# A change to a kernel

A Trainium2 kernel in raw Bass for eight cores. Each change is traced through the code before it is run; then its result is given, and at the end why.

## The inputs

From the reference program:

~~~python
kernel_name = 'mk_prb_d1_jaxref_1024_b3e958'
def setup_inputs(seed: int = 0):
    np.random.seed(seed)
    _w = jnp.asarray
    def _L0_attn_setup():
        import jax, jax.numpy as jnp
        import numpy as np
        EMBED_DIM = 1024
        NUM_HEADS = 16
        HEAD_DIM = EMBED_DIM // NUM_HEADS
        key = jax.random.key(seed)
        k1, k2, k3 = jax.random.split(key, 3)
        B, S, E = (2, 2048, EMBED_DIM)
        x = jax.random.normal(k1, (B, S, E), dtype=jnp.float32)
        w_qkv = jax.random.normal(k2, (3 * E, E), dtype=jnp.float32) * (1.0 / np.sqrt(E))
        w_out = jax.random.normal(k3, (E, E), dtype=jnp.float32) * (1.0 / np.sqrt(E))
        return {'x': x, 'w_qkv': w_qkv, 'w_out': w_out}
    _L0_attn_in = _L0_attn_setup()
    def _L0_ffn_setup():
        import jax, jax.numpy as jnp
        import numpy as np
        B, S, D, H, E, K = (4, 2048, 1024, 4096, 4, 2)
        key = jax.random.key(seed)
        ks = jax.random.split(key, 7)
        s1 = 1.0 / np.sqrt(D)
        s2 = 1.0 / np.sqrt(H)
        return {'x': jax.random.normal(ks[0], (B, S, D), jnp.float32), 'w1': jax.random.uniform(ks[1], (E, D, H), jnp.float32, -s1, s1), 'b1': jax.random.uniform(ks[2], (E, H), jnp.float32, -s1, s1), 'w2': jax.random.uniform(ks[3], (E, H, D), jnp.float32, -s2, s2), 'b2': jax.random.uniform(ks[4], (E, D), jnp.float32, -s2, s2), 'wr': jax.random.uniform(ks[5], (D, E), jnp.float32, -s1, s1), 'br': jax.random.uniform(ks[6], (E,), jnp.float32, -s1, s1)}
    _L0_ffn_in = _L0_ffn_setup()
    _d = {
        "L0_attn_x": _L0_attn_in["x"],
        "L0_attn_w_qkv": _L0_attn_in["w_qkv"],
        "L0_attn_w_out": _L0_attn_in["w_out"],
        "L0_ffn_w1": _L0_ffn_in["w1"],
        "L0_ffn_b1": _L0_ffn_in["b1"],
        "L0_ffn_w2": _L0_ffn_in["w2"],
        "L0_ffn_b2": _L0_ffn_in["b2"],
        "L0_ffn_wr": _L0_ffn_in["wr"],
        "L0_ffn_br": _L0_ffn_in["br"],
    }
    _x0 = _d["L0_attn_x"]
    _d["L0_attn_x"] = jax.random.normal(jax.random.fold_in(jax.random.key(seed), 1), (8, 2048, 1024), dtype=_x0.dtype)
    del _x0
    return _d
~~~

## The kernel

This version passes the check below. Parts that the changes do not touch are left out, as marked.

~~~python
import contextlib
import numpy as np
import concourse.bass as bass
import concourse.mybir as mybir
from concourse.bass_utils import run_bass_kernel_spmd
F32 = mybir.dt.float32
BF16 = mybir.dt.bfloat16
I32 = mybir.dt.int32
AF = mybir.ActivationFunctionType
ALU = mybir.AluOpType
AX = mybir.AxisListType
S = 2048
D = 1024
NE = 4
HID = 4096
NTS = 16
NDC = 8
NPAIR = 8
# ... lines 19 to 21 left out
NQT = 8
STEPS = [(hp, qt, s) for hp in range(NPAIR) for qt in range(NQT) for s in range(qt + 1)]
N_ST = len(STEPS)
PER_PAIR = N_ST // NPAIR
def is_last(i):
    return STEPS[i][2] == STEPS[i][1]
def is_first(i):
    return STEPS[i][2] == 0
def blocks_of(i):
    hp, qt, s = STEPS[i]
    return (2 * s, 256), (2 * s + 1, 128 if s == qt else 256)
def step_cost(i):
    return 0.9 if is_last(i) else 1.0
LAST_N = np.cumsum([is_last(i) for i in range(N_ST)]).tolist()
LOG_PIECES = [(ts, k, half) for ts in range(NTS) for k in range(NE) for half in range(2)]
ROUTE = ("logits", "max", "cmp", "mask", "gate", "gate2")
LATE = ("cum", "slot", "high", "low", "B01", "B234", "A0", "A1", "A2", "A3")
# ... lines 39 to 41 left out
    return (9 * (i + 1)) // 10 >= len(LOG_PIECES)
N_LOG = min(i for i in range(N_ST) if last_logit(i)) + 1
STEP_GATE2 = N_LOG + 5
STEP_LATE = N_LOG + 14
def tile_groups():
    order = []
    for ts in range(NTS):
        order.append(("v", 0, ts))
        if ts % 4 == 3:
            order += [("k", 0, ts // 4), ("q", 0, ts // 4)]
# ... lines 52 to 58 stand in the diff
            if at[0] == 0:
                order.append(todo[0])
            at[0] += 1
            n, got = n - 1, got + 1
            if at[0] == size[todo[0][0]]:
                done.add(todo.pop(0))
                at[0] = 0
                end = True
        return got, end
    def until(key):
        got = 0
        while key not in done:
# ... lines 71 to 83 stand in the diff
                if hp < 4:
                    vs = [("v", 1, ts) for ts in range(4 * hp, 4 * hp + 4)]
# ... lines 86 to 92 stand in the diff
                h2, q2, s2 = STEPS[k]
# ... lines 94 to 100 stand in the diff
        if 2 * j >= STEP_LATE + len(LATE) and n_list < NE:
            todo.insert(1 if todo and at[0] else 0, ("list", n_list))
            n_list += 1
            pops -= 16
        if hp < NPAIR - 1:
            want = max(0, int(round(tot * min(1.0, cum / (0.97 * all_)))) - pops)
# ... lines 107 to 113 stand in the diff
        else:
# ... lines 115 to 136 stand in the diff
    out, pos = [], 0
    for g in ORDER[N_FRONT:]:
        pos += SIZE[g[0]]
# ... lines 140 to 145 stand in the diff
    wqk_h = nc.dram_tensor("wqk", [NPAIR, 128, 2048], F32, kind="ExternalInput")
    wv_h = nc.dram_tensor("wv", [2, 128, 4096], F32, kind="ExternalInput")
    wo_h = nc.dram_tensor("wo", [128, 8192], F32, kind="ExternalInput")
    w1_h = nc.dram_tensor("w1", [NE, D, HID], F32, kind="ExternalInput")
    b1_h = nc.dram_tensor("b1", [NE, HID], F32, kind="ExternalInput")
    w2_h = nc.dram_tensor("w2", [NE, HID, D], F32, kind="ExternalInput")
    b2_h = nc.dram_tensor("b2", [NE, D], F32, kind="ExternalInput")
    wr_h = nc.dram_tensor("wrt", [NE, D], F32, kind="ExternalInput")
    br_h = nc.dram_tensor("br", [NE], F32, kind="ExternalInput")
    y_h = nc.dram_tensor("y", [S, D], F32, kind="ExternalOutput")
    xn_h = nc.dram_tensor("xn_tm", [S, D], BF16, kind="Internal")
    crow_h = nc.dram_tensor("crow", [NE, D], F32, kind="Internal")
    y2 = y_h.ap().rearrange("n (h d) -> (n h) d", h=2)
# ... lines 159 to 162 left out
    def small(name, shape, dt=F32):
        size = 2 if dt == BF16 else 4
        for s in shape[1:]:
            size *= s
        t = at(name, shape, dt, top[0])
        top[0] += (size + 31) // 32 * 32
# ... lines 169 to 226 left out
    assert top[0] <= SMALL, top[0]
# ... lines 228 to 236 left out
    xn_fm = at("xn_fm", [128, NDC * S], BF16, o_xn)
    v_sb = at("v_sb", [128, NTS * 1536], BF16, o_v)
    q_sb = [at(f"q{i}", [128, S], BF16, o_qk + 8192 * i) for i in range(2)]
    k_sb = [at(f"k{i}", [128, S], BF16, o_qk + 4096 + 8192 * i) for i in range(2)]
    p_sb = [at(f"p{i}", [128, 1024], BF16, o_p + 2048 * i) for i in range(4)]
    nb = [at(f"nb{i}", [128, 1024], F32, o_p + 8192 + 4096 * i) for i in range(2)]
    rcp = at("rcp", [128, 512], F32, o_p + 16384)
    b1st = at("b1st", [32, 512], F32, o_p + 16384)
    cat = at("cat", [128, NPAIR * S], BF16, o_cat)
# ... lines 246 to 258 left out
    xt = [at(f"xt{t}", [128, 1024], F32, o) for t, o in
          enumerate([o_cat + 4096 * t for t in range(8)] + [o_p + 4096 * t for t in range(4)])]
    xnb = [at(f"xnb{i}", [128, 1024], BF16, (o_g if i < 4 else o_qk) + 2048 * i) for i in range(8)]
    xl = [at(f"xl{i}", [128, 1024], F32, o) for i, o in
          enumerate((o_g, o_g + 4096, o_cat + 24576, o_cat + 28672))]
    xr = [at(f"xr{i}", [128, 1024], F32, o) for i, o in enumerate((o_wp, o_wp + 4096, o_g, o_g + 4096))]
# ... lines 265 to 269 left out
    yh = at("yh", [128, 512], F32, o_v + 34816 + 12288)
    cp = at("cp", [128, 512], F32, o_p + 16384)
    w2b = [at(f"w2b{i}", [128, 4096], BF16, o_qk + 8192 * i) for i in range(4)]
    yacc = at("yacc", [128, NT * 1024], F32, o_cat)
    xg = [at("xg0", [128, 8 * XS], BF16, o_xg), at("xg1", [128, 8 * XS], BF16, o_wv)]
    xstA = [at(f"xstA{i}", [128, 1024], BF16, o_g + 2048 * i) for i in range(3)]
    xstB = [at(f"xstB{i}", [128, 1024], BF16, o_wv + 18432 + 2048 * i) for i in range(3)]
    assert o_xg + 18432 <= nc.sbuf_top - base, (o_xg + 18432, nc.sbuf_top - base)
    SC = [nc.alloc_psum_tensor(f"SC{i}", [128, 1024], F32) for i in range(3)]
# ... lines 279 to 285 stand in the diff
    def sem(name):
        return ctx.enter_context(nc.semaphore(name))
    s_con, s_b1, s_br, s_wr = sem("consts"), sem("b1"), sem("br"), sem("wr")
    s_x, s_xl = [sem(f"x{t}") for t in range(NXT)], [sem(f"xl{b}") for b in range(4)]
    s_wv, s_wq, s_wo = [sem("wv0"), sem("wv1")], [sem("wq0"), sem("wq1")], sem("wo")
    s_b1t, s_b1c = sem("b1_transposed"), sem("b1_copied")
    s_mv, s_r = sem("mean_var"), sem("rstd")
    s_xnb, s_xs, s_tin = sem("xnb_made"), [sem(f"xn_stored{b}") for b in range(8)], sem("xn_transposed")
    s_tea = sem("xn_evicted")
    s_g, s_gev, s_gea = sem("group_done"), sem("group_evicted_dve"), sem("group_evicted_act")
    s_lx = sem("logits_of_tile")
    s_qk, s_exp, s_msk, s_av = sem("scores"), sem("exp"), sem("masked"), sem("values")
    s_nb, s_ln, s_rcp, s_cat = sem("acc_copied"), sem("log_sum"), sem("inv_sum"), sem("cat_made")
    s_dif, s_ex, s_msk2, s_lists = sem("gate_dif"), sem("gate_exp"), sem("mask2_made"), sem("list_operands")
    s_idx, s_hp, s_hps, s_hidx = sem("idx_made"), sem("half_made"), sem("half_shifted"), sem("half_idx_made")
    s_xy, s_y0 = sem("x_in_y"), [sem(f"y0_{b}") for b in range(4)]
    s_ga, s_xg, s_xz = [sem(f"gathA{t}") for t in range(3)], sem("xgA_made"), sem("xg_zeroed")
# ... lines 303 to 309 left out
    def v_pair(half, ts):
        return bass.AP(v_sb, ts * 1536 + half * 768, [[NTS * 1536, 128], [192, 4], [128, 2], [1, 64]])
    class Stage:
        def __init__(self, slot0, chunks, half):
            self.slot0, self.chunks, self.half = slot0, chunks, half
            self.n = len(chunks)
            self.at = [sum(chunks[:k]) for k in range(self.n)]
            self.py = {}
            for step in range(8):
                for t in (["h"] if half else []) + list(range(NT)):
# ... lines 320 to 349 left out
    def sp_ffn(s, st):
        f = st.half
# ... lines 352 to 365 left out
    def sp_prog(s):
        for ts in range(NTS):
# ... lines 368 to 375 left out
        s.wait_ge(s_tin, NTS)
        for b in range(8):
            s.wait_ge(s_xs[b], 32)
        for ts in range(NTS):
# ... lines 380 to 382 left out
        for ts in range(NTS):
            s.wait_ge(s_av, N_LOG + 2 * ts)
            s.dma_start(y_h.ap()[ts * 128:(ts + 1) * 128, :], x_h.ap()[ts * 128:(ts + 1) * 128, :]).then_inc(s_xy, 16)
# ... lines 386 to 388 left out
        for t in range(9):
            s.wait_ge(s_ga[t % 3], 16 * (t // 3 + 1))
            sp_rows(s, 0, t, xstA[t % 3]).then_inc(s_xg, 16)
        s.wait_ge(s_xg, 16 * 9)
        s.wait_ge(s_av, N_ST)
# ... lines 394 to 398 left out
    def pool_wqk(g, hp):
        g.dma_start(wp[hp % 2][:], wqk_h.ap()[hp]).then_inc(s_wq[hp % 2], 16)
    def pool_wv(g, i):
        g.dma_start(wv[i][:], wv_h.ap()[i]).then_inc(s_wv[i], 16)
    def pool_w1(g, step, b):
        e_, u = divmod(step, 2)
        g.dma_start(w1b[b][:].rearrange("p (dc hh) -> p dc hh", hh=512),
                    w1_h.ap()[e_, :, u * 2048 + b * 512:u * 2048 + (b + 1) * 512]
                    .rearrange("(dc p) hh -> p dc hh", p=128)).then_inc(s_w1[b], 16)
    def pool_w2(g, step, b):
        e_, u = divmod(step, 2)
# ... lines 410 to 415 left out
    def pool_expert_rows(g, st, e_, ts):
        for t in ts:
            m = rows_before(st.half, e_) + t
# ... lines 419 to 421 left out
    def pool_scatter(g, q, src, sem_):
        g.indirect_dma_start(y_h.ap(), bass.IndirectOffsetOnAxis(idx_sb[:, q:q + 1], 0), src, None,
                             compute_op=ALU.add).then_inc(sem_, 16)
    def pool_const(g, e_, t):
        q = e_ * 16 + 8 + t
        if t == 0:
            g.indirect_dma_start(y_h.ap(), bass.IndirectOffsetOnAxis(uidx[:, q:q + 1], 0), cful[0:64, :],
                                 None, compute_op=ALU.add).then_inc(s_scc, 16)
        else:
            pool_scatter(g, q, cful[:], s_scc)
    def pool_ffn(g, st):
        f = st.half
# ... lines 434 to 440 left out
        for step in range(8):
            e_, u = divmod(step, 2)
# ... lines 443 to 446 left out
            if step < 7:
                for b in range(4):
                    g.wait_ge(s_h, H0[f] + (step * 16 + 4 * b + 4) * st.n)
                    pool_w1(g, step + 1, b)
                    if f and step == 0 and b == 0:
                        for k in range(4):
                            g.wait_ge(s_y0[k], 64)
# ... lines 454 to 460 left out
            if f:
                g.wait_ge(s_yhf, e_ + 1)
                g.indirect_dma_start(y2, bass.IndirectOffsetOnAxis(hidx[:, e_:e_ + 1], 0), yh[:], None,
                                     compute_op=ALU.add).then_inc(s_sch, 16)
            for t in range(NT):
                if t == 0:
                    g.wait_ge(s_yf, (0 if f else 4) + e_ + 1)
                else:
                    g.wait_ge(s_pye, PY0[f] + st.py[(step, t)] + 1)
                pool_scatter(g, st.tile_q(e_, t), yacc[:, t * 1024:(t + 1) * 1024], s_sc)
                if f:
                    pool_const(g, e_, t)
# ... lines 473 to 478 stand in the diff
        g.memset(ceps[:], 1e-5)
        g.memset(cneg8[:], -8.0)
        g.drain()
        g.affine_select(out=ident[:], in_=ident[:], compare_op=ALU.is_equal,
                        fill=0.0, base=0, pattern=[[-1, 128]], channel_multiplier=1)
        g.affine_select(out=identb[:], in_=identb[:], compare_op=ALU.is_equal,
                        fill=0.0, base=0, pattern=[[-1, 128]], channel_multiplier=1).then_inc(s_con)
        pool_wv(g, 0)
        pool_wqk(g, 0)
# ... lines 488 to 490 left out
        g.memset(bass.AP(v_sb, 64, [[NTS * 1536, 128], [192, NTS * NPAIR], [1, 64]]), 1.0)
# ... lines 492 to 513 left out
                        compare_op=ALU.is_gt, fill=0.0, base=0,
                        pattern=[[1, 4], [-1, 4]], channel_multiplier=0)
        g.affine_select(out=tri_bf[:], in_=tri_bf[:], compare_op=ALU.is_ge, fill=0.0,
                        base=0, pattern=[[1, 128]], channel_multiplier=-1).then_inc(s_con)
        for ts in range(NTS):
            if ts == 12:
                pool_wqk(g, 1)
                pool_wv(g, 1)
            g.wait_ge(s_xnb, ts + 1)
            g.dma_start(xn_h.ap()[ts * 128:(ts + 1) * 128, :], xnb[ts % 8][:]).then_inc(s_xs[ts % 8], 16)
# ... lines 524 to 529 stand in the diff
            if i == 6 * PER_PAIR:
                g.wait_ge(s_idx, 1)
                g.dma_start(wo[:], wo_h.ap()).then_inc(s_wo, 16)
            if hp == 6 and i % 12 == 0:
                if rows:
                    g.wait_ge(s_xg, 16 * rows)
# ... lines 536 to 554 stand in the diff
            pool_ffn(g, rest)
    cursor = [0, 0]
    def pe_group_mm(t, n):
        while n > 0:
            place, dc = cursor
# ... lines 560 to 568 stand in the diff
                if kind in "kq":
                    hp, tt = gr[1:]
                    t.wait_ge(s_wq[hp % 2], 16 * (hp // 2 + 1))
                    t.wait_ge(s_tea, 4 * tt + 4)
                if kind == "v":
                    half, ts = gr[1:]
                    t.wait_ge(s_wv[half], 16)
                    t.wait_ge(s_tea, ts + 1)
                if kind == "o":
                    t.wait_ge(s_wo, 16)
                    t.wait_ge(s_cat, 28 + gr[1] // 4 + 1)
                if kind == "rank":
                    t.wait_ge(s_msk2, 1)
                if kind == "list":
                    t.wait_ge(s_lists, gr[1] + 1)
            if kind == "rank":
                t.matmul(FB[0][:, 0:64], tri[:], mask2[:], start=True, stop=True)
                t.matmul(FB[0][:, 64:128], onesq[:], mask2[:], start=True, stop=True).then_inc(s_g)
            elif kind == "list":
                e_, ts = gr[1], dc
                m = t.matmul(FB[b][:, 0:80], amat[e_][:, ts * 128:(ts + 1) * 128],
                             bmat[:, (ts * 4 + e_) * 80:(ts * 4 + e_ + 1) * 80], start=(ts == 0), stop=(ts == NTS - 1))
                if ts == NTS - 1:
                    m.then_inc(s_g)
            else:
                if kind == "v":
                    half, ts = gr[1:]
                    lhs = xn_fm[:, dc * S + ts * 128:dc * S + (ts + 1) * 128]
                    rhs = wv[half][:, dc * 512:(dc + 1) * 512]
                elif kind == "o":
                    ts, half = gr[1:]
                    lhs = cat[:, dc * S + ts * 128:dc * S + (ts + 1) * 128]
                    rhs = wo[:, dc * 1024 + half * 512:dc * 1024 + (half + 1) * 512]
                else:
                    hp, tt = gr[1:]
# ... lines 604 to 610 stand in the diff
            if cursor[1] == SIZE[kind]:
                cursor[0], cursor[1] = place + 1, 0
            n -= 1
    def pe_xn(t, ts):
        tb = SC[ts % 2]
        t.wait_ge(s_xnb, ts + 1)
        if ts >= 2:
            t.wait_ge(s_tea, ts - 1)
        for dc in range(NDC):
            m = t.matmul(tb[:, dc * 128:(dc + 1) * 128], xnb[ts % 8][:, dc * 128:(dc + 1) * 128],
                         identb[:], start=True, stop=True)
        m.then_inc(s_tin)
    def pe_scores(t, i):
        hp, qt, s = STEPS[i]
        if i >= 3:
            t.wait_ge(s_exp, i - 2)
        elif i < 2:
            t.wait_ge(s_tea, NTS)
        if is_first(i) or s % 2 == 0:
            t.wait_ge(s_gev, max(EV_DVE[PLACE[("k", hp, (2 * s + 1) // 4)]], EV_DVE[PLACE[("q", hp, qt // 2)]]))
        for u, (kb, n) in enumerate(blocks_of(i)):
            for h in range(2):
                m = t.matmul(SC[i % 3][:, h * 512 + u * 256:h * 512 + u * 256 + n],
                             k_sb[hp % 2][h * 64:h * 64 + 64, kb * 128:(kb + 1) * 128],
                             q_sb[hp % 2][h * 64:h * 64 + 64, (qt + 1) * 256 - n:(qt + 1) * 256],
                             start=True, stop=True)
        m.then_inc(s_qk)
    def pe_values(t, i):
        hp, qt, s = STEPS[i]
        if is_last(i):
            t.wait_ge(s_msk, LAST_N[i])
        else:
            t.wait_ge(s_exp, i + 1)
        g = ("v", hp // 4, 2 * s + 1)
        if on_act(g):
            t.wait_ge(s_gea, EV_ACT[PLACE[g]])
        else:
            t.wait_ge(s_gev, EV_DVE[PLACE[g]])
        if i == 0:
            prev = max(p for p in range(N_FRONT) if BANK[ORDER[p]] == 1)
            t.wait_ge(s_gea if on_act(ORDER[prev]) else s_gev,
                      (EV_ACT if on_act(ORDER[prev]) else EV_DVE)[prev])
        elif is_first(i):
            t.wait_ge(s_nb, LAST_N[i - 1])
        for u, (kb, n) in enumerate(blocks_of(i)):
            for h in range(2):
                m = t.matmul(ACC[:, h * 256 + 256 - n:h * 256 + 256],
                             v_sb[:, kb * 1536 + hp * 192 + h * 64:kb * 1536 + hp * 192 + h * 64 + 128],
                             p_sb[i % 4][:, h * 512 + u * 256:h * 512 + u * 256 + n],
                             start=(kb == 0 and h == 0), stop=(kb == 2 * qt + 1 and h == 1))
        m.then_inc(s_av)
    def pe_ffn(t, st):
        f, n = st.half, st.n
        for step in range(8):
            e_, u = divmod(step, 2)
# ... lines 666 to 671 left out
                if f:
                    t.wait_ge(s_xz, e_ + 1)
            for hc in range(16):
                b = hc // 4
                if hc % 4 == 0:
                    t.wait_ge(s_w1[b], 16 * (W0[f] + step + 1))
                for k in range(n):
                    i = (step * 16 + hc) * n + k
                    if i >= 4:
                        t.wait_ge(s_gelu, H0[f] + i - 3)
# ... lines 682 to 688 stand in the diff
                    for dc in range(NDC):
                        m = t.matmul(bank[:, 0:st.chunks[k]],
                                     w1b[b][:, dc * 512 + (hc % 4) * 128:dc * 512 + (hc % 4 + 1) * 128],
                                     xg[e_ % 2][:, dc * XS + st.at[k]:dc * XS + st.at[k] + st.chunks[k]],
                                     start=(dc == 0), stop=(dc == NDC - 1))
                    m.then_inc(s_h)
            for tt in (["h"] if f else []) + list(range(NT)):
                i = st.py[(step, tt)]
                if PY0[f] + i >= 2:
                    t.wait_ge(s_pye, PY0[f] + i - 1)
                pt = PY[i % 2]
                for hc in range(16):
                    b = hc // 4
                    if i % (NT + f) == 0:
                        t.wait_ge(s_gelu, H0[f] + (step * 16 + hc + 1) * n)
                        if hc % 4 == 0:
                            t.wait_ge(s_w2[b], 16 * (W0[f] + step + 1))
                    for half in range(2):
                        w = w2b[b][:, (hc % 4) * 1024 + half * 512:(hc % 4) * 1024 + (half + 1) * 512]
                        if tt == "h":
                            m = t.matmul(pt[half * 64:half * 64 + 64, 0:512],
                                         h_sb[:, hc * CAP + 1024:hc * CAP + 1088], w,
                                         start=(hc == 0), stop=(hc == 15))
                        else:
                            m = t.matmul(pt[:, half * 512:(half + 1) * 512],
# ... lines 714 to 716 left out
    def pe_prog(t):
        t.wait_ge(s_con, 1)
        t.wait_ge(s_b1, 16)
        for e_ in range(NE):
            m = t.transpose(PC[0:128, e_ * 32:(e_ + 1) * 32], b1st[0:32, e_ * 128:(e_ + 1) * 128],
# ... lines 722 to 725 left out
        t.wait_ge(s_b1c, 1)
        for ts in range(NTS):
            pe_group_mm(t, 8)
            if ts % 4 == 3:
                pe_group_mm(t, 8)
            if ts + 2 < NTS:
                pe_xn(t, ts + 2)
            if ts % 4 == 3:
                pe_group_mm(t, 8)
# ... lines 735 to 750 stand in the diff
        t.wait_ge(s_pye, MAIN_PY)
        with t.If(t.value_load(nmxi[0:1, 0:1]) > CAP - 1):
            pe_ffn(t, rest)
# ... lines 754 to 761 stand in the diff
                     SC[ts % 2][:, 0:1024].rearrange("p (c t) -> p c t", t=128), AF.Identity).then_inc(s_tea)
    def act_rstd(a, ts):
        a.wait_ge(s_mv, ts + 1)
        a.activation(std_a[:, ts:ts + 1], mv3[:, ts:ts + 1, 1], AF.Ln, bias=ceps[:, 0:1])
        a.drain()
        a.activation(r_a[:, ts:ts + 1], std_a[:, ts:ts + 1], AF.Exp, scale=-0.5).then_inc(s_r)
    def act_exp(a, i):
        a.wait_ge(s_qk, i + 1)
        if i >= 4:
            a.wait_ge(s_av, i - 3)
        n = 384 if is_last(i) else 512
        a.activation(p_sb[i % 4][:].rearrange("p (h c) -> p h c", h=2)[:, :, 0:n],
                     SC[i % 3][:].rearrange("p (h c) -> p h c", h=2)[:, :, 0:n],
                     AF.Exp, bias=cneg8[:, 0:1], scale=0.125).then_inc(s_exp)
    def act_inverse(a, m):
        b = nb[m % 2]
        a.wait_ge(s_nb, 2 * m + 2)
        if m >= 1:
            a.wait_ge(s_cat, m)
        a.activation(rcp[0:64, :], b[64:128, 0:512], AF.Ln)
        a.activation(rcp[64:128, :], b[0:64, 512:1024], AF.Ln).then_inc(s_ln)
        a.wait_ge(s_ln, m + 1)
        a.activation(rcp[:], rcp[:], AF.Exp, scale=-1.0).then_inc(s_rcp)
    def act_ffn(a, st):
        f, n = st.half, st.n
        for step in range(8):
            e_, u = divmod(step, 2)
# ... lines 789 to 797 left out
    def act_prog(a):
        a.wait_ge(s_con, 1)
        a.wait_ge(s_b1t, 1)
        a.activation(b1_sb[:], PC[:, 0:128], AF.Identity).then_inc(s_b1c)
        for m in range(NTS + 4):
            if m < NTS:
                act_rstd(a, m)
            if 2 <= m < NTS + 2:
                act_xn_out(a, m - 2)
            if m >= 4:
                act_v_out(a, m - 4)
        act_exp(a, 0)
        for i in range(N_ST):
            if i + 1 < N_ST:
                act_exp(a, i + 1)
# ... lines 813 to 821 stand in the diff
            act_ffn(a, rest)
    lgt3 = lgt[:].rearrange("p (t k) -> p t k", k=4)
    l_e = bass.AP(lgt, 0, [[64, 128], [4, 16], [1, 4], [0, 4]])
    l_j = bass.AP(lgt, 0, [[64, 128], [4, 16], [0, 4], [1, 4]])
    cmpa4 = cmpa[:].rearrange("p (t e j) -> p t e j", e=4, j=4)
    cmpb4 = cmpb[:].rearrange("p (t e j) -> p t e j", e=4, j=4)
    def dve_logit(v, ts, k, half):
        if half == 0:
            v.drain()
        if (k, half) == (0, 0):
            v.wait_ge(s_xl[ts % 4], 16 * (ts // 4 + 1))
        m = v.scalar_tensor_tensor(
            junk[:, half * 512:(half + 1) * 512], xl[ts % 4][:, half * 512:(half + 1) * 512], mv[:, 2 * ts:2 * ts + 1],
            wr_bc[:, k * 1024 + half * 512:k * 1024 + (half + 1) * 512], ALU.subtract, ALU.mult,
            accum_out=lraw[:, half * 64 + ts * 4 + k:half * 64 + ts * 4 + k + 1])
        if (k, half) == (NE - 1, 1):
            m.then_inc(s_lx)
    def dve_route(v, what):
        v.drain()
        if what == "logits":
            v.tensor_tensor(lgt[:], lraw[:, 0:64], lraw[:, 64:128], ALU.add)
            v.drain()
            v.tensor_tensor(lgt3, lgt3, bass.AP(r_a, 0, [[16, 128], [1, 16], [0, 4]]), ALU.mult)
            v.drain()
            v.tensor_tensor(lgt3, lgt3, bass.AP(br_bc, 0, [[4, 128], [0, 16], [1, 4]]), ALU.add)
# ... lines 847 to 851 left out
        if what == "cmp":
# ... lines 853 to 855 left out
            v.tensor_tensor(cmpb4, cmpb4, bass.AP(lowt, 0, [[16, 128], [0, 16], [4, 4], [1, 4]]), ALU.mult)
            v.drain()
            v.tensor_tensor(cmpa[:], cmpa[:], cmpb[:], ALU.add)
        if what == "mask":
            v.tensor_reduce(cnt[:], cmpa[:].rearrange("p (q j) -> p q j", j=4), AX.X, ALU.add)
            v.drain()
            v.tensor_single_scalar(mask2[:], cnt[:], 1.5, ALU.is_le).then_inc(s_msk2)
        if what == "gate":
            v.wait_ge(s_ex, 1)
            v.tensor_tensor(g2a[:], exa[:], mask2[:], ALU.mult)
            v.drain()
            v.tensor_reduce(Sa[:], g2a[:].rearrange("p (t k) -> p t k", k=4), AX.X, ALU.add)
            v.drain()
            v.reciprocal(rSa[:], Sa[:])
        if what == "gate2":
            v.tensor_tensor(agate[:].rearrange("p (t k) -> p t k", k=4), g2a[:].rearrange("p (t k) -> p t k", k=4),
                            bass.AP(rSa, 0, [[16, 128], [1, 16], [0, 4]]), ALU.mult)
# ... lines 873 to 880 left out
        if what == "cum":
# ... lines 882 to 884 left out
            for lev in range(4):
# ... lines 886 to 888 left out
                v.tensor_tensor(dst[:, d:64], src[:, d:64], src[:, 0:64 - d], ALU.add)
                v.drain()
        if what == "slot":
# ... lines 892 to 895 left out
            v.tensor_tensor(spf[:], spf[:], cumB[:], ALU.add)
            v.drain()
            v.tensor_copy(nmxi[:], nmxf[:])
            v.tensor_tensor(unf[:].rearrange("p (ts k) -> p ts k", k=4), bass.AP(tid_f, 0, [[16, 128], [1, 16], [0, 4]]),
                            bass.AP(nef, 0, [[4, 128], [0, 16], [1, 4]]), ALU.add)
# ... lines 901 to 905 left out
            v.tensor_tensor(spf[:], spf[:], mask2[:], ALU.mult)
            v.drain()
            v.tensor_tensor(posf[:], spf[:], unf[:], ALU.add)
        scr3 = scr[:].rearrange("p (q k) -> p q k", k=16)
        if what == "high":
# ... lines 911 to 913 left out
            v.tensor_reduce(high[:], scr3, AX.X, ALU.add)
        if what == "low":
            v.scalar_tensor_tensor(low[:], high[:], -128.0, posf[:], ALU.mult, ALU.add)
# ... lines 917 to 919 left out
        if what == "B01":
            v.tensor_scalar_mul(b3[:, :, 0, :], scr3, tid_f[:, 0:1])
            v.tensor_tensor(bass.AP(bmat, 16, [[5120, 128], [320, 16], [80, 4], [1, 16]]),
                            scr[:].rearrange("p (t e k) -> p t e k", e=4, k=16),
                            bass.AP(iota16, 0, [[16, 128], [1, 16], [0, 4], [0, 16]]), ALU.mult)
        if what == "B234":
            for c, g in enumerate((g1, g2, g3)):
                v.tensor_tensor(b3[:, :, 2 + c, :], scr3, bass.AP(g, 0, [[64, 128], [1, 64], [0, 16]]), ALU.mult)
# ... lines 928 to 932 left out
    def dve_lists(v):
# ... lines 934 to 937 left out
        v.scalar_tensor_tensor(f3, l3[:, :, 1, :], 128.0, l3[:, :, 0, :], ALU.mult, ALU.add)
        v.tensor_tensor(g3d, l3[:, :, 2, :], l3[:, :, 3, :], ALU.add)
        v.drain()
        v.tensor_tensor(g3d, g3d, l3[:, :, 4, :], ALU.add)
        v.tensor_copy(idx_sb[:], idx_f[:]).then_inc(s_idx)
        v.drain()
        v.tensor_scalar(omg[:], gate_sb[:], -1.0, 1.0, ALU.mult, ALU.add)
        v.tensor_copy(hpf[0:64, 0:4], f3[0:64, :, 8])
        v.tensor_copy(hpf[0:64, 4:8], g3d[0:64, :, 8]).then_inc(s_hp)
    def dve_half_lists(v):
        g3d = gate_sb[:].rearrange("p (e k) -> p e k", e=NE)
        v.tensor_scalar(not63[:], last63[:], -1.0, 1.0, ALU.mult, ALU.add)
        v.wait_ge(s_hps, 32)
        v.drain()
        v.tensor_scalar(hidx[:], hpf[:, 0:4], 2.0, upper[:, 0:1], ALU.mult, ALU.add).then_inc(s_hidx)
        v.tensor_scalar(hgate[:], hpf[:, 4:8], last63[:, 0:1], not63[:, 0:1], ALU.mult, ALU.add)
        v.tensor_scalar(g3d[:, :, 8], g3d[:, :, 8], from63[:, 0:1], None, ALU.mult)
        v.drain()
        v.tensor_scalar(homg[:], hgate[:], -1.0, 1.0, ALU.mult, ALU.add)
    def dve_group_out(v, gr):
# ... lines 958 to 964 stand in the diff
            v.tensor_copy(dst[:, tt * 512:(tt + 1) * 512], bank).then_inc(s_gev)
        elif gr[0] == "v":
            half, ts = gr[1:]
# ... lines 968 to 974 stand in the diff
            v.tensor_copy(spf[:], FB[0][:, 0:64])
            v.tensor_copy(totf[:], FB[0][:, 64:128]).then_inc(s_gev)
        else:
            v.tensor_copy(lst[:, gr[1] * 80:(gr[1] + 1) * 80], bank[:, 0:80]).then_inc(s_gev)
            if PLACE[gr] == max(PLACE[("list", e_)] for e_ in range(NE)):
                dve_lists(v)
    def dve_mask(v, i):
        v.wait_ge(s_exp, i + 1)
        d = p_sb[i % 4][:].rearrange("p (b c) -> p b c", b=4)[:, :, 0:128]
        v.tensor_tensor(d, d, bass.AP(tri_bf, 0, [[128, 128], [0, 4], [1, 128]]), ALU.mult).then_inc(s_msk)
# ... lines 985 to 999 stand in the diff
        v.wait_ge(s_py, st.py[(step, "h")] + 1)
        if step == 0:
            for b in range(4):
                v.wait_ge(s_y0[b], 64)
        if u == 0:
            v.wait_ge(s_sch, 16 * e_)
            v.wait_ge(s_b2, 16 * (e_ + 1))
            for k in range(2):
                m = v.scalar_tensor_tensor(yh[64 * k:64 * k + 64, :], pt[64 * k:64 * k + 64, 0:512],
                                           hgate[64 * k:64 * k + 64, e_:e_ + 1],
                                           b2bc[64 * k:64 * k + 64, 512 * k:512 * k + 512], ALU.mult, ALU.add)
            m.then_inc(s_pye)
        else:
            v.scalar_tensor_tensor(yh[:], pt[:, 0:512], hgate[:, e_:e_ + 1], yh[:], ALU.mult, ALU.add).then_inc(s_pye)
# ... lines 1014 to 1019 left out
    def dve_const(v, e_):
        v.wait_ge(s_cbc, 16 * (e_ + 1))
        v.wait_ge(s_scc, 16 * 8 * e_)
        v.tensor_tensor(cful[:], cbc[:], b2bc[:], ALU.add).then_inc(s_cful)
        for k in range(2):
            m = v.scalar_tensor_tensor(yh[64 * k:64 * k + 64, :], cbc[64 * k:64 * k + 64, 512 * k:512 * k + 512],
                                       homg[64 * k:64 * k + 64, e_:e_ + 1], yh[64 * k:64 * k + 64, :],
                                       ALU.mult, ALU.add)
        m.then_inc(s_yhf)
    def dve_ffn(v, st):
        f = st.half
        for step in range(8):
            e_, u = divmod(step, 2)
            if f:
                dve_half(v, st, step)
            for t in range(NT):
# ... lines 1036 to 1040 left out
                if u == 1 and t > 0:
                    v.scalar_tensor_tensor(ya, cbc[:], c1, ya, ALU.mult, ALU.add)
                    v.drain()
                v.wait_ge(s_py, i + 1)
                if u == 0 and f:
                    if t == 0:
                        v.wait_ge(s_sc, 16 * e_ * NT)
                    v.scalar_tensor_tensor(ya, pt[:], gate_sb[:, q:q + 1], b2bc[:], ALU.mult, ALU.add).then_inc(s_pye)
                elif u == 0:
# ... lines 1050 to 1052 left out
                else:
                    v.scalar_tensor_tensor(ya, pt[:], gate_sb[:, q:q + 1], ya, ALU.mult, ALU.add).then_inc(s_pye)
                    if t == 0:
# ... lines 1056 to 1060 left out
                        v.scalar_tensor_tensor(ya, cbc[:], c1, ya, ALU.mult, ALU.add).then_inc(s_yf)
# ... lines 1062 to 1070 left out
    def dve_item(v, i):
        for piece in logits_at(i):
            dve_logit(v, *piece)
        if N_LOG <= i < N_LOG + 6:
            dve_route(v, ROUTE[i - N_LOG])
        if STEP_LATE <= i < STEP_LATE + len(LATE):
            dve_route(v, LATE[i - STEP_LATE])
    def dve_prog(v):
        front = ORDER[:N_FRONT]
        for m in range(NTS + 1):
            if m < NTS:
# ... lines 1082 to 1088 left out
            if m >= 1:
# ... lines 1090 to 1094 left out
                v.tensor_scalar(xnb[ts % 8][:], xt[ts % NXT][:], mv[:, 2 * ts:2 * ts + 1], r_a[:, ts:ts + 1],
                                ALU.subtract, ALU.mult).then_inc(s_xnb)
            if m >= 8 and m % 4 == 0:
                dve_group_out(v, ("k", 0, m // 4 - 2))
                dve_group_out(v, ("q", 0, m // 4 - 2))
        for tt in (3,):
            dve_group_out(v, ("k", 0, tt))
            dve_group_out(v, ("q", 0, tt))
        v.wait_ge(s_con, 2)
        v.tensor_copy(tid_f[:], tid_i[:])
        v.tensor_copy(iota128[:], i128[:])
        v.tensor_copy(iota16[:], i128[:, 0:16])
        v.tensor_scalar(thr16[:], i128[:, 0:16], 128.0, 128.0, ALU.mult, ALU.add)
# ... lines 1108 to 1145 stand in the diff
        dve_ffn(v, main)
        v.drain()
        with v.If(v.value_load(nmxi[0:1, 0:1]) > CAP - 1):
            v.tensor_scalar(omg[:], gate_sb[:], -1.0, None, ALU.mult)
            v.drain()
            dve_ffn(v, rest)
    with nc.Block() as blk:
        blk.sync(sp_prog)
        blk.gpsimd(pool_prog)
        blk.tensor(pe_prog)
# ... lines 1156 to 1185 left out
~~~

## The check

Each version is built for the chip and then run in the instruction-level simulator with its race detector on. The run must end, and the outputs must be finite and agree with the reference within bounds. A version can fail by a data race, a semaphore race, a deadlock, NaN or inf, wrong values, a read of memory that it has not written, or a refusal by the build. The simulator fills memory that was never written with NaN and refuses most reads of bytes that still belong to an earlier tile. The race detector takes semaphore waits and drains, with what follows from them, as order. Queue order serves between TensorE's matmuls and transposes, except in the row-tile case below; on another engine it does not order a compute instruction's write after an earlier compute instruction's read, whatever the distance. It also counts as data races, when nothing orders them, two engines on one PSUM bank and 32-partition quadrant, reads included; two matmuls from different row tiles of one tiling mode into one bank and quadrant; and two Pool instructions in which different Q7 cores both read or both write the same 16 partitions, the cores being counted from each operand's start partition. A wait on an engine's compute instruction covers its earlier compute instructions. Most reads of SBUF or PSUM bytes last written under another tensor's name are refused, padding included.

## Change 1, to the kernel above

~~~diff
--- before.py
+++ after.py
@@ -52,7 +52,7 @@
     n_front = len(order)
     size = {"k": 8, "q": 8, "v": 8, "o": 8, "rank": 1, "list": 16}
     todo, done, at = [], set(order), [0]
-    n_qk, n_a, n_b, n_c = [[0] * (N_ST // 2) for _ in range(4)]
+    n_qk, n_a, n_b, n_c = [[0] * (N_ST // 2 + 1) for _ in range(4)]
     def pull(n):
         got, end = 0, False
         while n > 0 and todo and not end:
@@ -71,13 +71,13 @@
             got += pull(1)[0]
         return got
     pops = n_list = 0
-    for j in range(N_ST // 2):
+    for j in range(N_ST // 2 + 1):
         i = 2 * j
-        hp, qt, s = STEPS[i]
-        if i % PER_PAIR == 0:
+        hp = min(i // PER_PAIR, NPAIR - 1)
+        if i % PER_PAIR == 0 and i < N_ST:
             while todo and hp > 0:
                 n_qk[j] += pull(1)[0]
-            if hp < NPAIR - 1:
+            if i < 7 * PER_PAIR:
                 a = []
                 for tt in range(4):
                     a += [("k", hp + 1, tt), ("q", hp + 1, tt)]
@@ -86,7 +86,7 @@
                     a = [x for pr in zip(a[0::2], a[1::2], vs) for x in pr]
                 todo += a
                 tot = 8 * len(a)
-            cum, all_ = 0.0, sum(step_cost(k) for k in range(i, i + PER_PAIR))
+            cum, all_ = 0.0, sum(step_cost(k) for k in range(i, min(i + PER_PAIR, N_ST)))
             pops = 0
         for k in (i + 2, i + 3):
             if k < N_ST:
@@ -94,7 +94,7 @@
                 m = until(("k", h2, (2 * s2 + 1) // 4)) + until(("q", h2, q2 // 2))
                 n_qk[j] += m
                 pops += m
-        cum += step_cost(i) + step_cost(i + 1)
+        cum += sum(step_cost(k) for k in (i, i + 1) if k < N_ST)
         if j == (N_LOG + 4) // 2 + 1:
             todo.insert(1 if todo and at[0] else 0, ("rank",))
             pops -= 1
@@ -107,7 +107,7 @@
         else:
             want = 8
         n_a[j], end = pull(min(2, want))
-        if not end or is_last(i):
+        if not end or (i >= 2 and is_last(i - 2)):
             n_b[j], end = pull(want - n_a[j])
             if not end:
                 n_c[j], end = pull(want - n_a[j] - n_b[j])
@@ -115,22 +115,27 @@
             n_c[j], end = pull(want - n_a[j])
         pops += n_a[j] + n_b[j] + n_c[j]
         for k in (i, i + 1):
-            for kb, _ in blocks_of(k):
-                assert ("v", hp // 4, kb) in done
-        for k in (i - 4, i - 3):
+            if k < N_ST:
+                assert all(("v", STEPS[k][0] // 4, kb) in done for kb, _ in blocks_of(k))
+        for k in (i - 6, i - 5):
             if hp == NPAIR - 1 and k >= 7 * PER_PAIR and is_last(k) and STEPS[k][1] % 2 == 1:
                 q = STEPS[k][1] // 2
                 todo += [("o", ts, half) for ts in range(4 * q, 4 * q + 4) for half in range(2)]
+    n_loop = len(order)
     todo += [("o", ts, half) for ts in range(NTS) for half in range(2)
              if ("o", ts, half) not in done and ("o", ts, half) not in todo]
     while todo:
         pull(1)
-    return order, size, n_front, n_qk, n_a, n_b, n_c
-ORDER, SIZE, N_FRONT, N_QK, N_A, N_B, N_C = tile_groups()
+    return order, size, n_front, n_loop, n_qk, n_a, n_b, n_c
+ORDER, SIZE, N_FRONT, N_LOOP, N_QK, N_A, N_B, N_C = tile_groups()
 PLACE = {g: n for n, g in enumerate(ORDER)}
-BANK = {g: ((n + 1) % 2 if n < N_FRONT else 0) for n, g in enumerate(ORDER)}
+BANK = {g: (n + 1) % 2 if n < N_FRONT else 0 if n < N_LOOP else (2, 3, 4, 0)[(n - N_LOOP) % 4]
+        for n, g in enumerate(ORDER)}
 def on_act(g):
-    return g[0] == "v" and g[1] == 0
+    return g[0] == "v" and g[1] == 0 or g[0] == "o" and g[2] == 1 and PLACE[g] >= N_LOOP
+def before_in_bank(n):
+    same = [p for p in range(n) if BANK[ORDER[p]] == BANK[ORDER[n]]]
+    return same[-1] if same else -1
 EV_ACT = np.cumsum([on_act(g) for g in ORDER]).tolist()
 EV_DVE = np.cumsum([not on_act(g) for g in ORDER]).tolist()
 def finished(start, n):
@@ -140,6 +145,10 @@
         if start < pos <= start + n:
             out.append(g)
     return out, start + n
+def rows_done(j):
+    start = sum(N_QK[:j]) + sum(N_A[:j]) + sum(N_B[:j]) + sum(N_C[:j])
+    out, _ = finished(start, N_QK[j] + N_A[j] + N_B[j] + N_C[j])
+    return [g[1] for g in out if g[0] == "o" and g[2] == 1]
 def build_nc():
     nc = bass.Bass("TRN2", target_bir_lowering=False)
     x_h = nc.dram_tensor("x", [S, D], F32, kind="ExternalInput")
@@ -279,7 +288,7 @@
     PC = nc.alloc_psum_tensor("PC", [128, 512], F32)
     PF = nc.alloc_psum_tensor("PF", [128, 512], F32)
     ACC = PC
-    FB = [PF, PC]
+    FB = [PF[:], PC[:], SC[0][:, 0:512], SC[0][:, 512:1024], SC[1][:, 0:512]]
     PH = [SC[2][:, 0:512], SC[2][:, 512:1024], PC[:], PF[:]]
     PY = [SC[0][:], SC[1][:]]
     ctx = contextlib.ExitStack()
@@ -473,6 +482,19 @@
         g.wait_ge(s_sc, 16 * (32 if f else 64))
         g.wait_ge(s_scc, 16 * 32)
         g.wait_ge(s_sch, 16 * 4)
+    def pool_cat(g, m):
+        hp, q = divmod(m, 4)
+        g.wait_ge(s_rcp, m + 1)
+        o = hp * S + q * 512
+        g.tensor_tensor(cat[0:64, o:o + 512], nb[m % 2][0:64, 0:512], rcp[0:64, :], ALU.mult)
+        g.tensor_tensor(cat[64:128, o:o + 512], nb[m % 2][64:128, 512:1024], rcp[64:128, :], ALU.mult).then_inc(s_cat)
+        g.wait_ge(s_cat, m + 1)
+    def pool_add_y(g, ts):
+        for half in range(2):
+            gr = ("o", ts, half)
+            g.wait_ge(s_gea if on_act(gr) else s_gev, (EV_ACT if on_act(gr) else EV_DVE)[PLACE[gr]])
+        g.dma_start(y_h.ap()[ts * 128:(ts + 1) * 128, :], xr[ts % 4][:], accum_op=ALU.add
+                    ).then_inc(s_y0[ts % 4], 16)
     def pool_prog(g):
         g.memset(ident[:], 1.0)
         g.memset(identb[:], 1.0)
@@ -524,6 +546,8 @@
         rows = 0
         for i in range(N_ST):
             hp = STEPS[i][0]
+            if i >= 5 and is_last(i - 5) and STEPS[i - 5][1] % 2 == 1:
+                pool_cat(g, LAST_N[i - 5] // 2 - 1)
             if i % PER_PAIR == 0 and hp < NPAIR - 2:
                 g.wait_ge(s_g, PLACE[("q", hp, 3)] + 1)
                 pool_wqk(g, hp + 2)
@@ -536,19 +560,26 @@
                 for t in range(rows, rows + 3):
                     pool_gather(g, t, xstA[t % 3], s_ga[t % 3])
                 rows += 3
+                for k in range(3):
+                    g.wait_ge(s_ga[k], 16 * (rows // 3))
             if i == 7 * PER_PAIR:
                 g.wait_ge(s_g, PLACE[("q", 7, 3)] + 1)
                 for b in range(4):
                     pool_w1(g, 0, b)
-        g.wait_ge(s_xy, 16 * NTS)
-        for ts in range(NTS):
-            if ts == 12:
+                g.wait_ge(s_xy, 16 * NTS)
+            if i % 2 == 0 and i >= 7 * PER_PAIR + 2:
+                for ts in rows_done(i // 2 - 1):
+                    pool_add_y(g, ts)
+        for ts in rows_done(N_ST // 2 - 1):
+            pool_add_y(g, ts)
+        pool_cat(g, 31)
+        added = [ts for j in range(N_ST // 2) for ts in rows_done(j)]
+        for ts in range(len(added), NTS):
+            if ts == max(12, len(added)):
                 g.wait_ge(s_cat, 32)
                 for b in range(4):
                     pool_w2(g, 0, b)
-            g.wait_ge(s_gev, EV_DVE[PLACE[("o", ts, 1)]])
-            g.dma_start(y_h.ap()[ts * 128:(ts + 1) * 128, :], xr[ts % 4][:], accum_op=ALU.add
-                        ).then_inc(s_y0[ts % 4], 16)
+            pool_add_y(g, ts)
         g.wait_ge(s_hidx, 1)
         pool_ffn(g, main)
         with g.If(g.value_load(nmxi[0:1, 0:1]) > CAP - 1):
@@ -560,9 +591,7 @@
             gr = ORDER[place]
             kind, b = gr[0], BANK[gr]
             if dc == 0:
-                prev = place - 2 if place < N_FRONT else place - 1
-                if place == N_FRONT:
-                    prev = max(p for p in range(N_FRONT) if BANK[ORDER[p]] == 0)
+                prev = before_in_bank(place)
                 if prev >= 0:
                     t.wait_ge(s_gea if on_act(ORDER[prev]) else s_gev,
                               (EV_ACT if on_act(ORDER[prev]) else EV_DVE)[prev])
@@ -604,7 +633,7 @@
                     o = 0 if kind == "q" else 128
                     lhs = wp[hp % 2][:, dc * 256 + o:dc * 256 + o + 128]
                     rhs = xn_fm[:, dc * S + tt * 512:dc * S + (tt + 1) * 512]
-                m = t.matmul(FB[b][:], lhs, rhs, start=(dc == 0), stop=(dc == NDC - 1))
+                m = t.matmul(FB[b], lhs, rhs, start=(dc == 0), stop=(dc == NDC - 1))
                 if dc == NDC - 1:
                     m.then_inc(s_g)
             cursor[1] += 1
@@ -682,7 +711,9 @@
                     elif not f:
                         t.wait_ge(s_gelu, H0[f])
                     elif i == 3:
-                        t.wait_ge(s_gev, EV_DVE[-1])
+                        last = max(p for p in range(len(ORDER)) if BANK[ORDER[p]] == 0)
+                        t.wait_ge(s_gea if on_act(ORDER[last]) else s_gev,
+                                  (EV_ACT if on_act(ORDER[last]) else EV_DVE)[last])
                     elif i == 2:
                         t.wait_ge(s_nb, NPAIR * NQT)
                     bank = PH[i % 4]
@@ -735,16 +766,18 @@
         t.wait_ge(s_con, 2)
         pe_scores(t, 0)
         pe_scores(t, 1)
-        for j in range(N_ST // 2):
+        for j in range(N_ST // 2 + 1):
             i = 2 * j
             pe_group_mm(t, N_QK[j])
             if i + 2 < N_ST:
                 pe_scores(t, i + 2)
                 pe_scores(t, i + 3)
             pe_group_mm(t, N_A[j])
-            pe_values(t, i)
+            if j:
+                pe_values(t, i - 2)
             pe_group_mm(t, N_B[j])
-            pe_values(t, i + 1)
+            if j:
+                pe_values(t, i - 1)
             pe_group_mm(t, N_C[j])
         pe_group_mm(t, sum(SIZE[g[0]] for g in ORDER[cursor[0]:]) - cursor[1])
         pe_ffn(t, main)
@@ -754,8 +787,14 @@
     def act_v_out(a, ts):
         gr = ("v", 0, ts)
         a.wait_ge(s_g, PLACE[gr] + 1)
-        a.activation(v_pair(0, ts), FB[BANK[gr]][:].rearrange("p (a h c) -> p a h c", h=2, c=64),
+        a.activation(v_pair(0, ts), FB[BANK[gr]].rearrange("p (a h c) -> p a h c", h=2, c=64),
                      AF.Identity).then_inc(s_gea)
+    def act_o_out(a, gr):
+        ts = gr[1]
+        a.wait_ge(s_g, PLACE[gr] + 1)
+        if ts >= 4:
+            a.wait_ge(s_y0[ts % 4], 16 * (ts // 4))
+        a.activation(xr[ts % 4][:, 512:1024], FB[BANK[gr]], AF.Identity).then_inc(s_gea)
     def act_xn_out(a, ts):
         a.wait_ge(s_tin, ts + 1)
         a.activation(bass.AP(xn_fm, ts * 128, [[NDC * S, 128], [S, NDC], [1, 128]]),
@@ -813,9 +852,12 @@
             if i == N_LOG + 1:
                 a.wait_ge(s_dif, 1)
                 a.activation(exa[:], g2a[:], AF.Exp).then_inc(s_ex)
-            if i >= 2 and is_last(i - 2) and STEPS[i - 2][1] % 2 == 1:
-                act_inverse(a, LAST_N[i - 2] // 2 - 1)
+            if i >= 4 and is_last(i - 4) and STEPS[i - 4][1] % 2 == 1:
+                act_inverse(a, LAST_N[i - 4] // 2 - 1)
         act_inverse(a, 31)
+        for gr in ORDER[N_LOOP:]:
+            if on_act(gr):
+                act_o_out(a, gr)
         act_ffn(a, main)
         a.wait_ge(s_pye, MAIN_PY)
         with a.If(a.value_load(nmxi[0:1, 0:1]) > CAP - 1):
@@ -958,7 +1000,7 @@
         if on_act(gr):
             return
         v.wait_ge(s_g, PLACE[gr] + 1)
-        bank = FB[BANK[gr]][:]
+        bank = FB[BANK[gr]]
         if gr[0] in "kq":
             hp, tt = gr[1:]
             dst = (q_sb if gr[0] == "q" else k_sb)[hp % 2]
@@ -968,7 +1010,7 @@
             v.tensor_copy(v_pair(half, ts), bank.rearrange("p (a h c) -> p a h c", h=2, c=64)).then_inc(s_gev)
         elif gr[0] == "o":
             ts, half = gr[1:]
-            if half == 0 and ts >= 4:
+            if ts >= 4:
                 v.wait_ge(s_y0[ts % 4], 16 * (ts // 4))
             v.tensor_copy(xr[ts % 4][:, half * 512:(half + 1) * 512], bank).then_inc(s_gev)
         elif gr[0] == "rank":
@@ -985,15 +1027,11 @@
     def dve_acc(v, i):
         n = LAST_N[i] - 1
         m, half = divmod(n, 2)
+        if m >= 2:
+            v.wait_ge(s_cat, m - 1)
         v.wait_ge(s_av, i + 1)
         v.tensor_copy(bass.AP(nb[m % 2], half * 256, [[1024, 128], [512, 2], [1, 256]]),
                       ACC[:].rearrange("p (h c) -> p h c", h=2)).then_inc(s_nb)
-    def dve_cat(v, m):
-        hp, q = divmod(m, 4)
-        v.wait_ge(s_rcp, m + 1)
-        o = hp * S + q * 512
-        v.tensor_tensor(cat[0:64, o:o + 512], nb[m % 2][0:64, 0:512], rcp[0:64, :], ALU.mult)
-        v.tensor_tensor(cat[64:128, o:o + 512], nb[m % 2][64:128, 512:1024], rcp[64:128, :], ALU.mult).then_inc(s_cat)
     def dve_half(v, st, step):
         e_, u = divmod(step, 2)
         pt = PY[st.py[(step, "h")] % 2]
@@ -1108,38 +1146,36 @@
         v.wait_ge(s_wr, 16)
         v.wait_ge(s_br, 16)
         pos = 0
-        for j in range(N_ST // 2):
+        for j in range(N_ST // 2 + 1):
             i = 2 * j
             out, pos = finished(pos, N_QK[j])
             for gr in out:
                 dve_group_out(v, gr)
-            if is_last(i):
+            if i < N_ST and is_last(i):
                 dve_mask(v, i)
             out, pos = finished(pos, N_A[j])
             for gr in out:
                 dve_group_out(v, gr)
-            dve_item(v, i)
-            if is_last(i):
-                dve_acc(v, i)
-            if is_last(i + 1):
+            if i < N_ST:
+                dve_item(v, i)
+            if j and is_last(i - 2):
+                dve_acc(v, i - 2)
+            if i < N_ST and is_last(i + 1):
                 dve_mask(v, i + 1)
             out, pos = finished(pos, N_B[j])
             for gr in out:
                 dve_group_out(v, gr)
-            dve_item(v, i + 1)
-            if is_last(i + 1):
-                dve_acc(v, i + 1)
+            if i < N_ST:
+                dve_item(v, i + 1)
+            if j and is_last(i - 1):
+                dve_acc(v, i - 1)
             out, pos = finished(pos, N_C[j])
             for gr in out:
                 dve_group_out(v, gr)
-            for k in (i - 4, i - 3):
-                if k >= 0 and is_last(k) and STEPS[k][1] % 2 == 1:
-                    dve_cat(v, LAST_N[k] // 2 - 1)
             if i + 2 == 6 * PER_PAIR:
                 dve_half_lists(v)
             if i == 7 * PER_PAIR:
                 dve_zero(v, 0)
-        dve_cat(v, 31)
         out, pos = finished(pos, 10 ** 6)
         for gr in out:
             dve_group_out(v, gr)
~~~

### Trace

1. Hunks in order.
 - `tile_groups`: one more trip (j = 0..144), values lag one trip, o-groups are queued at `i - 6`/`i - 5`, and `n_loop` is new.
 - `BANK`: groups after `N_LOOP` cycle through (2, 3, 4, 0). `on_act` also takes their half 1. `before_in_bank` and `rows_done` are new.
 - `FB`: gains SC[0] low, SC[0] high and SC[1] low, and now holds APs.
 - Pool: `pool_cat` replaces `dve_cat`; `pool_add_y` runs partly in the loop; `s_ga` waits are added; the `s_xy` wait moves to step 252.
 - PE: bank wait through `before_in_bank`; the FFN wait at `i == 3` changes; values run at `i - 2`, `i - 1`.
 - ACT: `act_o_out` is new; `act_inverse` comes two steps later.
 - DVE: `dve_acc` lags and waits `s_cat`; the `s_y0` wait covers both halves; `dve_cat` is removed.

2. Do the lists keep their bounds? PER_PAIR = 36, N_ST = 288, so j = 144 gives i = 288. `hp` is clamped to 7, `cum` and the asserts test `k < N_ST`, and `is_last(i - 2)` reads 286. All indices are in range.

3. How many o-groups fall inside the loop? In pair 7 the odd-qt last steps are at offsets 2, 9, 20, 35. They are queued at trip offsets 8, 14 and 26 (35 would need 40 or 41). Queueing follows the pull, so pulls begin at offset 10. With `want = 8`, `n_a` takes 2 and `n_b` takes 6, one whole group per trip. Offsets 10, 12, ..., 36 make 14 groups: tiles 0 to 6. The tail is 32 - 14 = 18 groups, tiles 7 to 15.

4. Does the lag deadlock scores, exp and values? At trip i, PE issues scores i+2 and i+3, then values i-2 and i-1. Scores i+3 need exp(i); exp(i) needs `s_av >= i - 3`, that is values(i-4), issued one trip before. exp(i+2) needs values(i-2), issued after scores i+3 without needing exp(i+2). First trip: scores 2 and 3 need only exp(0). No cycle.

5. Is the accumulator handover safe? If i-2 is a last step, values(i-1) waits `s_nb`, and DVE runs `dve_acc(v, i - 2)` before the N_B evictions. PE's N_B group may wait for an N_A eviction, which DVE does earlier still. The order matches.

6. `pool_cat`: nb and rcp are F32 SBUF, cat is BF16 SBUF, and every operand starts at 0 or at 64 consistently. GpSimd may read and write SBUF. `g.wait_ge(s_rcp, m + 1)` orders it after ACT, which waited for `s_nb`. Reuse of nb is closed by `v.wait_ge(s_cat, m - 1)`, reuse of rcp by `a.wait_ge(s_cat, m)`. The cat bytes once held xt and xl[2..3]; DVE's reads of those precede its `s_nb` increments, so Pool follows them.

7. Can Pool and DVE wait on each other? `dve_acc` at offset 5 of a pair needs the cat of the previous pair's offset 35; Pool does it at offset 4, ACT's inverse being at offset 3. Near the end, acc(27) needs cat 29, done by Pool at offset 14. Before that Pool waits only for evictions of earlier trips: add_y(0) at offset 14 needs trip 12. `s_xy` needs `s_av` 143 + 30 = 173, long past at step 252. No cycle is visible.

8. Rows and tail of Pool: the last in-loop calls cover tile 5 (trip offset 32). `rows_done(143)` is empty, since tile 6 ends at trip 144. `added` therefore has 6 tiles and the tail loop does 6..15, with w2 at 12. Every tile is added once. Reuse of xr is closed by `s_y0` on both evicting engines.

9. First use of banks 2, 3 and 4: `before_in_bank` gives -1, so there is no wait. The last scores there are 285 (SC[0]) and 286 (SC[1]). Values 285 and 286 waited `s_exp` 286 and 287 before the tail, so ACT's reads are closed.

10. Who releases those banks to the FFN? Tail positions 0..17 map to banks (2, 3, 4, 0). Position 14 (tile 14, half 0) is bank 4 with DVE; 15 (tile 14, half 1) is bank 0 with ACT; 16 (tile 15, half 0) is bank 2 = SC[0] low with DVE; 17 is bank 3 with ACT.
 The FFN uses `PY = [SC[0][:], SC[1][:]]`. PY item 0 (tile "h") writes `pt[half * 64:half * 64 + 64, 0:512]`, which is SC[0] low; item 1 writes SC[1].

11. Which waits precede those writes? `if PY0[f] + i >= 2` skips `s_pye` for items 0 and 1 of the first block. `s_gelu` is an ACT increment; it covers position 17, which ACT evicts earlier, but not DVE's copies of 14 and 16. `s_w2` for step 0 was issued before add_y(12).
 The old `t.wait_ge(s_gev, EV_DVE[-1])` covered all DVE evictions. The new one takes the last bank-0 group, position 15, which is on ACT, so it waits `s_gea` only. PE's last tail wait on DVE is for position 12, when 16 starts.

12. Is there an indirect order from DVE's copies of 14 and 16? ACT at 17 waits `s_y0[3] >= 48`, which means add_y(11) and so DVE position 8 only. Pool's add_y(15) does wait for position 16, but the step-0 weights and expert-0 rows were issued before it. After the evictions DVE goes directly into `dve_ffn`, where `dve_half` itself waits `s_py`. The lines 666 to 671 of `pe_ffn` are partly unseen; the visible `s_xz` for expert 0 comes from `dve_zero` at step 252, too early.
 So the copy out of SC[0] low and PE's write into it are unordered. The Trainium skill's PSUM page asks for a semaphore guard per bank and quadrant; distance in time is no order.

13. Forecast: scheduling, cat and the y additions appear sound. The first fault met is a PSUM data race between DVE's eviction of o(15, 0), and of o(14, 0), and the first PY matmuls. It follows from missing waits, so a happens-before detector should report it on any schedule. The only doubt is in the unseen lines.

Verdict before the run: it fails with a data race (chance of passing: 9 in 100).

### Result

The version failed with a data race.

~~~text
PsumBankConflict: PSUM bank conflict (core 0): PE WRITE(SC0) and the earlier DVE READ(SC0) both use PSUM bank 0, partitions 0-31, and nothing orders them: the earlier instruction is DVE instruction #497 and engine PE is only synchronized with DVE instructions through #495.
Prior Instruction I-18128 : DVE TensorCopy out=[dt.float32@xr3_158_set:[[1024, 128], [1, 512]]] in=[dt.float32@SC0_set:[[1024, 128], [1, 512]]]  update:S[group_evicted_dve]++1
Current Instruction I-6902 :  PE Matmult out=[dt.float32@SC0_set:[[1024, 64], [1, 512]]] in=[dt.bfloat16@w2b0_169_set:[[4096, 128], [1, 512]], dt.bfloat16@h_sb_163_set+1024:[[17408, 128], [1, 64]]] start_tensor_calc=True stop_tensor_calc=False tile_size=(128, 64) tile_position=(0, 0) 
~~~

## Trying a fix

Steps 10 to 12 found it: DVE #497, writing xr3, is the copy of ("o", 15, 0) from SC0; I-6902 is the first "h" matmul. PE is ordered through #495 only. A repair can wait for every tail eviction before PY, as `EV_DVE[-1]` did for DVE.

~~~diff
--- before.py
+++ after.py
@@ -712,7 +712,6 @@
                         t.wait_ge(s_gelu, H0[f])
                     elif i == 3:
-                        last = max(p for p in range(len(ORDER)) if BANK[ORDER[p]] == 0)
-                        t.wait_ge(s_gea if on_act(ORDER[last]) else s_gev,
-                                  (EV_ACT if on_act(ORDER[last]) else EV_DVE)[last])
+                        t.wait_ge(s_gev, EV_DVE[-1])
+                        t.wait_ge(s_gea, EV_ACT[-1])
                     elif i == 2:
                         t.wait_ge(s_nb, NPAIR * NQT)
~~~

Both totals are awaited at `i == 3`, ahead of every PY item, so the copies out of SC[0], SC[1] and PF are all ordered. No cycle is visible: the last evictions need only the additions for tiles 10 and 11, which Pool issues without waiting for the FFN. The residual risk is a second fault in the FFN that this one hid, chiefly in left-out lines that relied on cat being made by DVE. Chance of passing: 80 in 100.

The patched version passed the check.

The run confirms that waiting for both totals at `i == 3` leaves no reported fault; the patched version was not run on a chip. The patch cures the race. It orders more than the banks require: the fourth hidden group now waits for copies that only PY must follow, though it needs just the bank-0 eviction. For ACT that eviction's own count would do, since the `s_gelu` waits ahead of PY item 0 already cover ACT's last copy. The DVE wait could stand before `pt = PY[i % 2]` at item 0. Neither wait was tested alone.

## Why change 1 failed

The deciding rule is in the Trainium skill's PSUM page: guard PSUM by bank and quadrant. In the passing kernel, groups after the front used only `PF`, so SC0 had no DVE reader here, and `t.wait_ge(s_gev, EV_DVE[-1])` covered every DVE eviction.

That page records real collisions for this pairing. A chip is therefore exposed too, though nothing shows that the two accesses would overlap in time (not run).

The trace in hindsight. Steps 10 to 12 decided it, and the message names their pair.

Three wordings are false. Step 4, "need only exp(0)": score 3 is (0, 2, 0), a first step, so it also waits `s_gev`. Step 6, "precede its `s_nb` increments": logit reads run to item 142, after 31 increments; they precede those for pairs 6 and 7, which reuse the bytes. Step 7, "Pool waits only for evictions": pair 7 also waits `s_g`, `s_xy` and, in `pool_cat(28)`, `s_rcp`, and its example, add_y(0), comes after `pool_cat(29)` in the same iteration, not before it.

Step 12's `s_xz` remark rests on left-out lines. The result settles that no unseen wait ordered o(15, 0). The second race named, o(14, 0) in SC[1] against item 1, was not reached; the wait in the patched version covers it.

To carry over. When evictions are spread over more PSUM banks and split between two engines, recheck each later writer of those banks, and any narrowed wait that once covered all evictions, for the engine that reads each bank last.
